# Filler matmuls on the tensor engine at chunk ends and before the expert phase

A Trainium2 kernel in raw Bass, reviewed for correctness before it was run.

## The reference

~~~python
import numpy as np
import jax
import jax.numpy as jnp
def _softmax(x, axis=-1):
    return jax.nn.softmax(x, axis=axis)
def _gelu(x):
    return jax.nn.gelu(x, approximate=True)
def _silu(x):
    return jax.nn.silu(x)
def _sigmoid(x):
    return jax.nn.sigmoid(x)
def _layernorm(x, axis=-1, eps=1e-05):
    m = jnp.mean(x, axis=axis, keepdims=True)
    v = jnp.var(x, axis=axis, keepdims=True)
    return (x - m) / jnp.sqrt(v + eps)
def _scatter_add(tgt, idx, src, axis=0):
    return tgt.at[idx].add(src)
def _segment_sum(src, seg, n):
    return jax.ops.segment_sum(src, seg, n)
kernel_name = 'mk_sandwich_d1_jaxref_r8_bd52fb'
def setup_inputs(seed: int=0):
    np.random.seed(seed)
    _w = jnp.asarray
    def _L0_attn_setup():
        import jax, jax.numpy as jnp
        import numpy as np
        B, S, E, H = (2, 256, 256, 16)
        NOPE, ROPE, VD = (128, 64, 128)
        QH = NOPE + ROPE
        LORA = 64
        ROPE_THETA = 10000.0
        EPS = 1e-06
        def _rope(xp, cos, sin):
            d2 = xp.shape[-1] // 2
            x1, x2 = (xp[..., :d2], xp[..., d2:])
            return jnp.concatenate([x1 * cos - x2 * sin, x2 * cos + x1 * sin], axis=-1)
        key = jax.random.key(seed)
        ks = jax.random.split(key, 5)
        sd = lambda n: 1.0 / np.sqrt(n)
        return {'x': jax.random.normal(ks[0], (B, S, E), jnp.float32), 'wq': jax.random.normal(ks[1], (E, H * QH), jnp.float32) * sd(E), 'wkv_a': jax.random.normal(ks[2], (E, LORA + ROPE), jnp.float32) * sd(E), 'wkv_b': jax.random.normal(ks[3], (LORA, H * (NOPE + VD)), jnp.float32) * sd(LORA), 'wo': jax.random.normal(ks[4], (H * VD, E), jnp.float32) * sd(H * VD), 'kv_norm_scale': jnp.ones((LORA,), jnp.float32)}
    _L0_attn_in = _L0_attn_setup()
    def _L0_ffn_setup():
        import jax, jax.numpy as jnp
        import numpy as np
        B, S, H = (1, 128, 256)
        F = 128
        E = 16
        K = 2
        NS = 1
        ROUTE_SCALE = 1.0
        key = jax.random.key(seed)
        ks = jax.random.split(key, 8)
        def w(k, shape, fan_in):
            return jax.random.normal(k, shape, jnp.float32) * fan_in ** (-0.5)
        return {'hidden_states': jax.random.normal(ks[0], (B, S, H), jnp.float32), 'gate_w': w(ks[1], (H, E), H), 'expert_bias': jnp.zeros((E,), jnp.float32), 'shared_gate_w': w(ks[2], (H, F * NS), H), 'shared_up_w': w(ks[3], (H, F * NS), H), 'shared_down_w': w(ks[4], (F * NS, H), F * NS), 'experts_gate_up': w(ks[5], (E, H, 2 * F), H), 'experts_down': w(ks[6], (E, F, H), F)}
    _L0_ffn_in = _L0_ffn_setup()
    _d = {'L0_attn_x': _L0_attn_in['x'], 'L0_attn_wq': _L0_attn_in['wq'], 'L0_attn_wkv_a': _L0_attn_in['wkv_a'], 'L0_attn_wkv_b': _L0_attn_in['wkv_b'], 'L0_attn_wo': _L0_attn_in['wo'], 'L0_attn_kv_norm_scale': _L0_attn_in['kv_norm_scale'], 'L0_ffn_gate_w': _L0_ffn_in['gate_w'], 'L0_ffn_expert_bias': _L0_ffn_in['expert_bias'], 'L0_ffn_shared_gate_w': _L0_ffn_in['shared_gate_w'], 'L0_ffn_shared_up_w': _L0_ffn_in['shared_up_w'], 'L0_ffn_shared_down_w': _L0_ffn_in['shared_down_w'], 'L0_ffn_experts_gate_up': _L0_ffn_in['experts_gate_up'], 'L0_ffn_experts_down': _L0_ffn_in['experts_down']}
    _x0 = _d['L0_attn_x']
    _d['L0_attn_x'] = jax.random.normal(jax.random.fold_in(jax.random.key(seed), 1), (1, 2048, 256), dtype=_x0.dtype)
    del _x0
    return _d
def reference(L0_attn_x, L0_attn_wq, L0_attn_wkv_a, L0_attn_wkv_b, L0_attn_wo, L0_attn_kv_norm_scale, L0_ffn_gate_w, L0_ffn_expert_bias, L0_ffn_shared_gate_w, L0_ffn_shared_up_w, L0_ffn_shared_down_w, L0_ffn_experts_gate_up, L0_ffn_experts_down):
    def _L0_attn_ref(x, wq, wkv_a, wkv_b, wo, kv_norm_scale):
        import jax, jax.numpy as jnp
        import numpy as np
        B, S, E, H = (2, 256, 256, 16)
        NOPE, ROPE, VD = (128, 64, 128)
        QH = NOPE + ROPE
        LORA = 64
        ROPE_THETA = 10000.0
        EPS = 1e-06
        def _rope(xp, cos, sin):
            d2 = xp.shape[-1] // 2
            x1, x2 = (xp[..., :d2], xp[..., d2:])
            return jnp.concatenate([x1 * cos - x2 * sin, x2 * cos + x1 * sin], axis=-1)
        b, s, _ = x.shape
        q = (x @ wq).reshape(b, s, H, QH).transpose(0, 2, 1, 3)
        q_nope, q_pe = (q[..., :NOPE], q[..., NOPE:])
        kva = x @ wkv_a
        ckv, k_pe = (kva[..., :LORA], kva[..., LORA:])
        ckv = ckv * jax.lax.rsqrt(jnp.mean(ckv * ckv, axis=-1, keepdims=True) + EPS)
        ckv = ckv * kv_norm_scale
        kv = (ckv @ wkv_b).reshape(b, s, H, NOPE + VD).transpose(0, 2, 1, 3)
        k_nope, v = (kv[..., :NOPE], kv[..., NOPE:])
        pos = jnp.arange(s, dtype=jnp.float32)
        inv = 1.0 / ROPE_THETA ** (jnp.arange(0, ROPE, 2, dtype=jnp.float32) / ROPE)
        ang = pos[:, None] * inv
        cos, sin = (jnp.cos(ang), jnp.sin(ang))
        q_pe = _rope(q_pe, cos, sin)
        k_pe = _rope(k_pe[:, None, :, :], cos, sin)
        qs = jnp.concatenate([q_nope, q_pe], axis=-1)
        ks_ = jnp.concatenate([k_nope, jnp.broadcast_to(k_pe, (b, H, s, ROPE))], axis=-1)
        scale = QH ** (-0.5)
        scores = jnp.einsum('bhqd,bhkd->bhqk', qs, ks_) * scale
        causal = jnp.tril(jnp.ones((s, s), dtype=bool))
        scores = jnp.where(causal, scores, jnp.finfo(scores.dtype).min)
        attn = jax.nn.softmax(scores, axis=-1)
        out = jnp.einsum('bhqk,bhkd->bhqd', attn, v)
        out = out.transpose(0, 2, 1, 3).reshape(b, s, H * VD)
        return out @ wo
    def _L0_ffn_ref(hidden_states, gate_w, expert_bias, shared_gate_w, shared_up_w, shared_down_w, experts_gate_up, experts_down):
        import jax, jax.numpy as jnp
        import numpy as np
        B, S, H = (1, 128, 256)
        F = 128
        E = 16
        K = 2
        NS = 1
        ROUTE_SCALE = 1.0
        b, s, h = hidden_states.shape
        x = hidden_states.reshape(-1, h)
        T = x.shape[0]
        router_logits = (x @ gate_w).astype(jnp.float32)
        scores = jax.nn.sigmoid(router_logits)
        _, selected = jax.lax.top_k(scores + expert_bias[None, :], K)
        top_scores = jnp.take_along_axis(scores, selected, axis=1)
        top_scores = top_scores / (top_scores.sum(-1, keepdims=True) + 1e-20)
        top_scores = top_scores * ROUTE_SCALE
        shared = jax.nn.silu(x @ shared_gate_w) * (x @ shared_up_w) @ shared_down_w
        comb = jnp.zeros((T, E), jnp.float32).at[jnp.arange(T)[:, None], selected].add(top_scores)
        routed = jnp.zeros_like(x)
        for e in range(E):
            gu = x @ experts_gate_up[e]
            g, u = jnp.split(gu, 2, axis=-1)
            routed = routed + comb[:, e:e + 1] * (jax.nn.silu(g) * u @ experts_down[e])
        return (shared + routed).reshape(b, s, h)
    x = L0_attn_x
    x = x + _layernorm(_L0_attn_ref(_layernorm(x, axis=-1), L0_attn_wq, L0_attn_wkv_a, L0_attn_wkv_b, L0_attn_wo, L0_attn_kv_norm_scale), axis=-1)
    x = x + _layernorm(_L0_ffn_ref(_layernorm(x, axis=-1), L0_ffn_gate_w, L0_ffn_expert_bias, L0_ffn_shared_gate_w, L0_ffn_shared_up_w, L0_ffn_shared_down_w, L0_ffn_experts_gate_up, L0_ffn_experts_down), axis=-1)
    return x
_drawn_inputs = setup_inputs
def setup_inputs(seed=0):
    import zlib
    import numpy as np
    out = dict(_drawn_inputs(seed))
    spreads = {'L0_attn_kv_norm_scale': (1.0, 0.2), 'L0_ffn_expert_bias': (0.0, 0.1)}
    factors = {}
    for name, (base, spread) in spreads.items():
        noise = np.random.default_rng([zlib.crc32(name.encode()), seed]).standard_normal(out[name].shape)
        drawn = base * np.exp(spread * noise) if base else spread * noise
        out[name] = jnp.asarray(drawn.astype(out[name].dtype))
    for name, factor in factors.items():
        out[name] = (out[name] * factor).astype(out[name].dtype)
    return out
~~~

## The kernel before

This version passed the check below.

Parts that the change does not touch are left out, as marked.

~~~python
from contextlib import ExitStack
import concourse.bass as bass
from concourse import mybir
F32 = mybir.dt.float32
F16 = mybir.dt.float16
BF16 = mybir.dt.bfloat16
U32 = mybir.dt.uint32
ALU = mybir.AluOpType
ACT = mybir.ActivationFunctionType
AX = mybir.AxisListType
P = 128
S, E = 2048, 256
NT = S // P
KE = E // P
H, NOPE, ROPE, VD, LORA = 16, 128, 64, 128, 64
QH = NOPE + ROPE
DK = LORA + ROPE
NP = H // 2
CQ = 512
NC = S // CQ
TC = CQ // P
HG = 4
NG = H // HG
QB = 4 * NG
NE, F = 16, 128
NX = NE + 1
TOPK = 2
MT = (TOPK * S + NE * (P - 1)) // P + 1
GT = NT + MT
XR = 4
SM_SCALE = float(QH) ** -0.5
LN_EPS, RMS_EPS = 1e-5, 1e-6
WS = 64.0
RAW = KE * 2 * F + E
LAG = 2
ST_RING, MX_RING, P_RING = 2, 2, 4
KT_AFTER, PE_AFTER = 7, 12
TURN_UNITS = [1, 2, 1, 0, 0, 1, 1, 1, 2, 1, 0, 0]
NEG = -1e30
ROOTS = 2 + (NT - TC) // 2
OUT_PARTS = [(g, j, j + TC // 2) for g in range(NC) for j in (0, TC // 2)]
C_ID, C_COS, C_SIN = 0, P, P + NT * ROPE // 2
C_SEL = C_SIN + NT * ROPE
C_BLK = C_SEL + 32
C_IOTA = C_BLK
C_TOK = C_IOTA + NE
C_ROW = C_TOK + NT
C_TILE = C_ROW + 2
C_END = C_TILE + MT
C_TAB = C_END
def attention_moe(nc, x, wq, wkv_a, wkv_b, wo, kv_scale, gate_w, bias, sh_gate, sh_up, sh_down,
                  ex_gu, ex_down, c32_d, c16_d, out):
    with ExitStack() as ctx:
        def sb(name, shape, dt=F32):
            return ctx.enter_context(nc.sbuf_tensor(name, shape, dt))
        def sem(name):
            return ctx.enter_context(nc.semaphore(name))
        c32 = sb("c32", [P, C_END])
        c16 = sb("c16", [P, 7 * P + H], BF16)
        kvs = sb("kvs", [P, LORA])
        biasb = sb("biasb", [P, NE])
# ... lines 62 to 65 left out
        WO = sb("WO", [P, NP, E])
# ... lines 67 to 102 left out
        A = sb("A", [P, 8192])
        B = sb("B", [P, 4096])
        C = sb("C", [P, 4096])
        D = sb("D", [P, 4096])
# ... lines 107 to 112 left out
        QT_A = A[:, :].bitcast(F16).rearrange("p (h w q) -> p h w q", h=H, w=2)
        QT_W = [w[:, :, :].rearrange("p a b -> p (a b)")[:, 0:8 * 2 * CQ].rearrange("p (h w q) -> p h w q", h=8, w=2)
# ... lines 115 to 141 left out
        OT = C[:, :]
# ... lines 143 to 157 left out
        tile_id = c32[:, C_TILE:C_END]
        identb, mask_qk, mask_kq, negident, zerob, before, onesb = (c16[:, i * P:(i + 1) * P] for i in range(7))
        of_head = c16[:, 7 * P:]
        xn2_d = nc.dram_tensor("xn2_rows", (S, E), F32, kind="Internal").ap()
        x1_d = nc.dram_tensor("x1_rows", (S, E), F32, kind="Internal").ap()
        res_d = nc.dram_tensor("results", (GT * P, E), F32, kind="Internal").ap()
        map_d = nc.dram_tensor("token_map", (NE * S, 1), F32, kind="Internal").ap()
        ps = ctx.enter_context(nc.psum_tensor("ps", [P, 8, 512], F32))
        BK_X, BK_O, BK_M = 4, 6, 7
# ... lines 167 to 209 left out
        CR_EXP, CR_PV, CR_SUM, CR_MX, CR_L, CR_O, CR = ST_RING, P_RING, P_RING, MX_RING, 2, 1, 2
# ... lines 211 to 235 left out
        HR = ROPE // 2
# ... lines 237 to 285 left out
        def _(sp):
# ... lines 287 to 296 left out
            sp.dma_start(map_d.rearrange("(p b c) o -> p b (c o)", p=P, c=P // 2),
                         zerob.bitcast(F32).unsqueeze(1).broadcast_to([P, NE * S // P // (P // 2), P // 2])
                         ).then_inc(map_zero, 16)
            sp.wait_ge(kfin_ready, 1)
# ... lines 301 to 345 left out
            for qc in range(NC):
# ... lines 347 to 355 left out
                for p in range(NP):
# ... lines 357 to 361 left out
                    if Q_IN_LOOP(qc):
                        G = (qc + 1) * NG + p // 2
# ... lines 364 to 416 left out
        def _(pool):
            def add_up(qc, p, half):
                KT = tiles_of(qc)
# ... lines 420 to 484 left out
        def _(act):
# ... lines 486 to 490 left out
            act.dma_start(c32[:, P:], c32_d[:, P:C_END]).then_inc(in_const, 16)
            act.dma_start(c16[:, :], c16_d.bitcast(BF16)).then_inc(in_const, 16)
            for a in range(2):
                hs = slice(a * H // 2, (a + 1) * H // 2)
# ... lines 495 to 574 left out
            def scores_to_probs(qc, p):
                KT = tiles_of(qc)
                n0 = first_kt(qc) + p * KT
                cuts = (KT // 2, KT - 5)
                G = (qc + 1) * NG + p // 2
# ... lines 580 to 730 left out
        def _(dve):
# ... lines 732 to 736 left out
            V = nc.vector
# ... lines 738 to 872 left out
            def maxima(qc, p, j):
                U = units(qc)
# ... lines 875 to 891 left out
            def pair(qc, p):
                KT = tiles_of(qc)
                nq, np_ = (qc, p + 1) if p < NP - 1 else (qc + 1, 0)
                ahead = nq < NC
                G = (qc + 1) * NG + p // 2
# ... lines 897 to 923 left out
            def part_sums(qc, p):
                dve.wait_ge(sum_done, CR_SUM + first_kt(qc) + (p + 1) * tiles_of(qc))
                V.tensor_reduce(Lp[:, bass.ds(2 * p, 2), :],
                                Pacc[:, p % 2].rearrange("p s (b c) -> p s b c", c=32),
                                AX.X, ALU.add, apply_transpose=True).then_inc(l_done, 1)
            def cut_expert(p, r):
                e = 2 * p + r
# ... lines 931 to 1133 left out
                V.tensor_tensor(scr[:, 320:336], end, n_tiles, ALU.subtract)
                link(V.tensor_scalar(scr[:, 336:352], iota, -float(S), float(NT * P), ALU.mult, ALU.add))
                link(V.scalar_tensor_tensor(out=scr[:, 352:368], in0=scr[:, 320:336], scalar=float(P),
                                            in1=scr[:, 336:352], op0=ALU.mult, op1=ALU.add))
                shift = scr[:, 1792:1792 + TOPK * NT * NE].rearrange("p (k t e) -> p k t e", k=TOPK, t=NT)
                for k in range(TOPK):
                    ins = V.tensor_tensor(shift[:, k], pick[:, k], scr[:, 352:368].unsqueeze(1).broadcast_to([P, NT, NE]),
                                          ALU.mult)
                link(ins)
                moved = scr[:, 1700:1700 + NT * TOPK].rearrange("p (t k) -> p t k", k=TOPK)
                for k in range(TOPK):
                    ins = V.tensor_reduce(moved[:, :, k], shift[:, k], AX.X, ALU.add)
                link(ins)
                V.tensor_tensor(res_i[:, :, :], moved, where[:, :, :], ALU.add).then_inc(res_ready, 1)
            def x_low(n, r):
                dve.wait_ge(exh_done, n + 1)
                V.tensor_tensor(xgl[:, r], ps[:, r, 0:E].rearrange("p (k c) -> p k c", k=KE), xgh[:, r],
                                ALU.subtract).then_inc(exl_done, 1)
            def product(n, r):
                dve.wait_ge(silu_done, n + 1)
                dve.wait_ge(ht_ready, n + 1)
                V.scalar_tensor_tensor(out=hx[:, r], in0=ps[:, 2 + r, F:2 * F], scalar=1 / WS, in1=sg[:, r],
                                       op0=ALU.mult, op1=ALU.mult).then_inc(h_ready, 1)
            def h_low(n, r):
                dve.wait_ge(hh_done, n + 1)
                V.tensor_tensor(hl[:, r], ps[:, 4 + r, 0:P], hh[:, r], ALU.subtract).then_inc(hl_done, 1)
            def step(n, r, k=None):
                if k is None or k < GT:
                    x_low(n, r % 2)
                if k is None or 0 <= k - 1 < GT:
                    product(n - 1, (r - 1) % 2)
                if k is None or 0 <= k - 2 < GT:
                    h_low(n - 2, r % 2)
            for k in range(XR):
                step(k, k, k)
                if k > 0:
                    (list_ends, list_of_tile, list_columns)[k - 1]()
            with dve.Fori(1, NT // XR - 1) as a:
                for r in range(XR):
                    step(XR * a + r, r)
            dve.wait_ge(tok_done, 1)
            V.tensor_copy(tok_i[:, :], ps[:, 0, E:E + MT]).then_inc(tok_ready, 1)
            with dve.Fori(NT // XR - 1, NT // XR + 3) as a:
                for r in range(XR):
                    step(XR * a + r, r)
            shares(NC - 1, 0)
            shares(NC - 1, 1)
            with dve.Fori(NT // XR + 3, NT // XR + 7) as a:
                for r in range(XR):
                    step(XR * a + r, r)
            result_rows()
            with dve.Fori(NT // XR + 7, GT // XR) as a:
                for r in range(XR):
                    step(XR * a + r, r)
            for k in range(GT, GT + 2):
                step(k, k % XR, k)
            def weighted(g, first, n):
                acc = parts_of(g, 0)
                for k in range(TOPK):
                    for j in range(first, n):
                        ins = V.scalar_tensor_tensor(out=acc[:, j], in0=parts_of(g, 2 + k)[:, j],
                                                     scalar=share[:, g * TC + j, k:k + 1], in1=acc[:, j],
                                                     op0=ALU.mult, op1=ALU.add)
                    link(ins)
                t0, t1 = g * TC + first, g * TC + n
                for t in range(t0, t1):
                    ins = V.bn_stats(st6[:, t, :], acc[:, t - g * TC])
                link(ins)
                for t in range(t0, t1):
                    ins = V.bn_aggr(mv[:, t, :], st6[:, t, :])
                link(ins)
                inv_std(t1, LN_EPS, src=mv[:, t0:t1, 1], first=t0)
                V.scalar_tensor_tensor(out=shiftb[:, t0:t1], in0=mv[:, t0:t1, 0], scalar=-1.0, in1=rstd[:, t0:t1],
                                       op0=ALU.mult, op1=ALU.mult).then_inc(shift_ready, 1)
            def residual(k, g, first, n):
                dve.wait_ge(normed, k + 1)
                acc = parts_of(g, 0)
                V.tensor_tensor(acc[:, first:n], acc[:, first:n], parts_of(g, 1)[:, first:n],
                                ALU.add).then_inc(out_ready, 1)
            for k, (g, first, n) in enumerate(OUT_PARTS):
                if first == 0:
                    dve.wait_ge(own_in[g], 32)
                dve.wait_ge(got_in[k], 16 * (n - first) * TOPK)
                weighted(g, first, n)
                if k:
                    residual(k - 1, *OUT_PARTS[k - 1])
            residual(len(OUT_PARTS) - 1, *OUT_PARTS[-1])
        @block.tensor
        def _(pe):
            T = nc.tensor
            def three(dst, ah, al, bh, bl, first=True, last=True):
                T.matmul(dst, ah, bh, start=first, stop=False)
                T.matmul(dst, ah, bl, start=False, stop=False)
                return T.matmul(dst, al, bh, start=False, stop=last)
            pe.wait_ge(in_ident, 16)
            pe.wait_ge(small_lo, 1)
            for t in range(NT + 1):
                if t < NT:
                    pe.wait_ge(xn_ready, t + 1)
                    if t >= 2:
                        pe.wait_ge(xl_done, t - 1)
                    for k in range(KE):
                        ins = T.transpose(ps[:, t % 2, k * P:(k + 1) * P], xn[:, t % 2, k * P:(k + 1) * P], ident)
                    ins.then_inc(xt_ready, 1)
                if t > 0:
                    u = t - 1
                    pe.wait_ge(xl_done, u + 1)
                    if u >= 2:
                        pe.wait_ge(kva_done, u - 1)
                    for k in range(KE):
                        tok = slice(u * P, (u + 1) * P)
                        ins = three(ps[:, 2 + u % 2, 0:DK], xnTh[:, k, tok], xnTl[:, k, tok],
                                    wsmh[:, k, 0:DK], wsml[:, k, 0:DK], k == 0, k == KE - 1)
                    ins.then_inc(kva_ready, 1)
            for h in range(H + 1):
                if h in (0, H // 2):
                    a = 2 * h // H
                    pe.wait_ge(in_wq[a], 16 * KE)
                    pe.wait_ge(in_wkvb[a], 16)
                    pe.wait_ge(in_wo[a], 16)
                if h < H:
                    if h >= 2:
                        pe.wait_ge(wt_done, h - 1)
                    b = 4 + h % 2
                    for k in range(KE):
                        T.transpose(ps[:, b, k * P:(k + 1) * P], wq_raw[:, k, h, 0:NOPE], ident)
                    for v in range(2):
                        ins = T.transpose(ps[:, b, 256 + v * LORA:256 + (v + 1) * LORA],
                                          wkvb_raw[0:LORA, h, v * NOPE:(v + 1) * NOPE], ident[0:LORA, 0:LORA])
                    ins.then_inc(wt_ready, 1)
                if h > 0:
                    g = h - 1
                    pe.wait_ge(wt_done, g + 1)
                    if g >= 2:
                        pe.wait_ge(wfl_done, g - 1)
                    b, w, o = 6 + g % 2, wT[:, g % 2, :], LORA * (g % 2)
                    for k in range(KE):
                        T.matmul(ps[:, b, k * LORA:(k + 1) * LORA], w[:, k * P:(k + 1) * P],
                                 w[:, 256:256 + LORA], start=True, stop=True)
                    T.matmul(ps[o:o + LORA, b, 128:384], w[:, 256 + LORA:384], wo_raw[:, g, :],
                             start=True, stop=True).then_inc(wf_ready, 1)
                    if g == KT_AFTER:
                        pe.wait_ge(kfin_ready, 1)
                        for t in range(NT):
                            ins = T.transpose(ps[:, t // TC, t % TC * P:(t % TC + 1) * P], kv[:, t, :], ident)
                            if t % TC == TC - 1:
                                ins.then_inc(kt_ready, 1)
            def turn_xn2(qc, k, bank):
                pe.wait_ge(xn2_ready, (qc + 1) * TC)
                src = ysb3 if qc == NC - 1 else yb
                for j in range(TC):
                    ins = T.transpose(ps[:, bank, j * P:(j + 1) * P], src[:, j, k * P:(k + 1) * P], ident)
                ins.then_inc(xt2_ready, 1)
            def logits(qc, bank):
                pe.wait_ge(x2l_done, (qc + 1) * KE)
                for j in range(TC):
                    for k in range(KE):
                        tok = slice(j * P, (j + 1) * P)
                        ins = three(ps[:, bank, j * NE:(j + 1) * NE], xn2_of(qc, 0)[:, k, tok], xn2_of(qc, 1)[:, k, tok],
                                    wsmh[:, k, DK:], wsml[:, k, DK:], k == 0, k == KE - 1)
                ins.then_inc(log_ready, 1)
            def ranks(qc, bank):
                pe.wait_ge(pickb_ready, qc + 1)
                pk = pickb[:, :, :].rearrange("p t e -> p (t e)")
                T.matmul(ps[:, bank, 64:64 + TC * NE], before, pk, start=True, stop=True)
                T.matmul(ps[:, bank, 64 + TC * NE:64 + 2 * TC * NE], onesb, pk, start=True,
                         stop=True).then_inc(rank_ready, 1)
            def project(G, b, bank):
                tok = slice(G // NG * CQ, (G // NG + 1) * CQ)
                cols = slice((G % NG * 4 + b) * P, (G % NG * 4 + b + 1) * P)
                for k in range(KE):
                    ins = three(ps[:, bank, :], WQh[:, k, cols], WQl[:, k, cols], xnTh[:, k, tok], xnTl[:, k, tok],
                                k == 0, k == KE - 1)
                ins.then_inc(qb_ready, 1)
            def project_half(G, i):
                tok = slice(G // NG * CQ + i * CQ // 2, G // NG * CQ + (i + 1) * CQ // 2)
                for x in range(2):
                    cols = slice((G % NG * 4 + 2 + x) * P, (G % NG * 4 + 3 + x) * P)
                    for k in range(KE):
                        ins = three(ps[:, BK_M, x * CQ // 2:(x + 1) * CQ // 2], WQh[:, k, cols], WQl[:, k, cols],
                                    xnTh[:, k, tok], xnTl[:, k, tok], k == 0, k == KE - 1)
                ins.then_inc(qb_ready, 1)
            def group_in(G):
                pe.wait_ge(lat_lo, 2 * G + 2)
                for i in range(4):
                    pe.wait_ge(*moved(G, i))
            def prime(r):
                for b in (2 * r, 2 * r + 1):
                    ins = T.matmul(ps[:, b, :], zerob, c16[:, 0:CQ], start=True, stop=True)
                ins.then_inc(primed, 1)
            def max_unit(qc, p, j):
                U = units(qc)
                if j == 0 and p % 2 == 0:
                    group_in(qc * NG + p // 2)
                s, i4, kc = j // (U // 2), j % (U // 2) // (qc + 1), j % (qc + 1)
                w = CQ if kc < qc else P * (i4 + 1)
                b = BK_X + j % MX_RING
                pe.wait_ge(mx_free, first_unit(qc) + p * U + j + 1)
                ins = T.matmul(ps[:, b, 0:w], qt(qc, 2 * p + s, 0)[:, i4 * P:(i4 + 1) * P],
                               KTh[:, kc * CQ:kc * CQ + w], start=True, stop=(kc < qc))
                if kc == qc:
                    ins = T.matmul(ps[:, b, w - P:w], identb, mask_qk, start=False, stop=True)
                ins.then_inc(mx_ready, 1)
            def spread(qc, p, s):
                k = 2 * (qc * NP + p) + s
                pe.wait_ge(m_ready, k + 1)
                for j in range(TC):
                    ins = T.matmul(ps[:, spread_bank(qc, p, s), j * P:(j + 1) * P],
                                   mrow[:, s, j:j + 1].broadcast_to([P, P]),
                                   negident, start=True, stop=True)
                ins.then_inc(wide_ready, 1)
            def scores(qc, p, kt, s):
                j = kt - TC * qc
                c0 = max(j, 0) * P
                keys = slice(kt * P, (kt + 1) * P)
                bk = 2 * (kt % ST_RING) + s
                qh, ql = (qt(qc, 2 * p + s, w)[:, c0:] for w in range(2))
                by_head = qc == kt == 0 and p
                if by_head and s == 0:
                    pe.wait_ge(head_seeded, p)
                if s == int(bool(by_head)):
                    pe.wait_ge(seeded, first_kt(qc) + p * tiles_of(qc) + kt + 1)
                for k, v in ((KTh, qh), (KTh, ql), (KTl, qh)):
                    ins = T.matmul(ps[:, bk, c0:], k[:, keys], v, start=False, stop=True, skip_group_check=True)
                if j >= 0:
                    ins = T.matmul(ps[:, bk, c0:c0 + P], identb, mask_kq, start=False, stop=True,
                                   skip_group_check=True)
                if s:
                    ins.then_inc(st_ready, 1)
            def values(qc, p, kt):
                KT = tiles_of(qc)
                c0 = max(kt - TC * qc, 0) * P
                if kt == 0:
                    pe.wait_ge(o_free, qc * NP + p + 1)
                    if qc == p == 0:
                        pe.wait_ge(wide_done, 2)
                    if qc and p == 0:
                        pe.wait_ge(z_ready, qc * TC)
                pe.wait_ge(exp_done, CR_EXP + first_kt(qc) + p * KT + kt + 1)
                for s in range(2):
                    ins = T.matmul(ps[LORA * s:LORA * (s + 1), BK_O, c0:], kv[:, kt, 0:LORA],
                                   Pr[:, kt % P_RING, s, c0:], start=(kt == 0), stop=(kt == KT - 1))
                ins.then_inc(pv_done, 1)
            def pair(qc, p):
                KT = tiles_of(qc)
                nq, np_ = (qc, p + 1) if p < NP - 1 else (qc + 1, 0)
                spreads = spread_slots(qc, p)
                G = (qc + 1) * NG + p // 2
                def between(slot):
                    if nq < NC and slot < 3 * KT:
                        for j in range(units_by(slot, qc, p), units_by(slot + 1, qc, p)):
                            max_unit(nq, np_, j)
                    if nq < NC and slot in spreads:
                        s = spreads.index(slot)
                        if s == 0 and Q_IN_LOOP(qc):
                            pe.wait_ge(rot_lo if p % 2 else lat_lo, 2 * G + 2)
                        elif s == 0 and qc == NC - 1 and p in (3, 4):
                            pe.wait_ge(x2l_done, (qc - 1) * KE + p - 2)
                        elif s == 0 and qc == NC - 1 and p == 5:
                            pe.wait_ge(log_out, qc)
                        else:
                            pe.wait_ge(wide_done, 2 * (nq * NP + np_) + s)
                        spread(nq, np_, s)
                    if Q_IN_LOOP(qc) and slot in (1, 8):
                        if slot == 8:
                            pe.wait_ge(rot_lo if p % 2 else lat_lo, 2 * G + 1)
                        elif p in (3, 4):
                            pe.wait_ge(x2l_done, (qc - 1) * KE + p - 2)
                        elif p == 5:
                            pe.wait_ge(log_out, qc)
                        elif p:
                            pe.wait_ge(wide_done, 2 * (qc * NP + p) + 2)
                        if p % 2:
                            project_half(G, slot // 8)
                        else:
                            project(G, slot // 8, BK_M)
                    if qc and 2 <= p <= 4 and slot == late(qc):
                        pe.wait_ge(wide_done, 2 * (nq * NP + np_) + 2)
                        if p <= 3:
                            turn_xn2(qc - 1, p - 2, BK_M)
                        if p == 4:
                            logits(qc - 1, BK_M)
                for kt in range(KT):
                    scores(qc, p, kt, 0)
                    between(3 * kt)
                    scores(qc, p, kt, 1)
                    between(3 * kt + 1)
                    if kt >= LAG:
                        values(qc, p, kt - LAG)
                    elif p:
                        values(qc, p - 1, KT - LAG + kt)
                    between(3 * kt + 2)
                between(3 * KT)
            pe.wait_ge(kl_done, NT // TC)
            pe.wait_ge(pe_lo, 4)
            pe.wait_ge(wfl_done, H)
            pe.wait_ge(in_const, 32)
            for G in range(2 * NG):
                for b in range(4):
                    if G:
                        pe.wait_ge(lat_lo if b < 2 else x_free, 2 * (G - 1) + b % 2 + 1)
                    project(G, b, b)
                    if b == 0 and G == 2 * NG - 1:
                        for s in range(2):
                            spread(0, 0, s)
                for j in first_units(G):
                    max_unit(0, 0, j)
            pe.wait_ge(lat_lo, 4 * NG)
            prime(0)
            pe.wait_ge(x_free, 4 * NG)
            prime(1)
            for qc in range(NC):
                KT = tiles_of(qc)
                for p in range(NP):
                    pair(qc, p)
                for kt in range(KT - LAG, KT):
                    values(qc, NP - 1, kt)
                def inv_spread(n):
                    if n >= 2:
                        pe.wait_ge(on_ready, qc * NP + n - 1)
                    for s in range(2):
                        h = 2 * n + s
                        ins = T.matmul(ps[LORA * s:LORA * (s + 1), inv_bank(n), :],
                                       of_head[0:3 * H, h:h + 1].broadcast_to([3 * H, LORA]), inv_rows[0:3 * H, :],
                                       start=True, stop=True)
                    ins.then_inc(spread_ready, 1)
                def out_product(j, n):
                    pe.wait_ge(on_ready, qc * NP + n + 1)
                    o = n * CQ + j * P
                    ins = T.matmul(ps[:, y_bank(j), 0:E], OT[:, o:o + P], WO[:, n, :],
                                   start=(n == 0), stop=(n == NP - 1))
                    if n == NP - 1:
                        ins.then_inc(mo_ready, 1)
                if qc < NC - 1:
                    prime(0)
                pe.wait_ge(l_done, CR_L + (qc + 1) * NP)
                pe.wait_ge(wide_done, min(2 * (qc + 1) * NP + 2, 2 * NC * NP))
                parts = Lp[:, :, :].rearrange("p h (j b) -> p h j b", b=4)
                for b in range(4):
                    ins = T.matmul(ps[32 * b:32 * b + 32, BK_M, 0:H * TC], quads, parts[:, :, :, b],
                                   start=True, stop=True)
                ins.then_inc(den_ready, 1)
                pe.wait_ge(o_free, CR_O + (qc + 1) * NP)
                pe.wait_ge(terms_ready, qc + 1)
                for j in range(TC):
                    ins = T.matmul(ps[0:3 * H, BK_O, j * P:(j + 1) * P],
                                   inv_terms[:, j, :, :].rearrange("p w h -> p (w h)"), identb,
                                   start=True, stop=True)
                ins.then_inc(turned_ready, 1)
                pe.wait_ge(inv_ready, qc + 1)
                pe.wait_ge(mx_free, CR_MX + (first_unit(qc + 1) + units(qc + 1) if qc < NC - 1 else first_unit(NC)))
                inv_spread(0)
                for n in range(NP):
                    if n + 1 < NP:
                        inv_spread(n + 1)
                    out_product(0, n)
                if qc:
                    ranks(qc - 1, 3)
                for j in range(1, TC):
                    for n in range(NP):
                        out_product(j, n)
                    if j == 1 and qc < NC - 1:
                        if qc:
                            pe.wait_ge(rank_read, qc)
                        prime(1)
                if qc < NC - 1:
                    pe.wait_ge(z_ready, qc * TC + 3)
            for k in range(KE):
                turn_xn2(NC - 1, k, 4 + k)
            logits(NC - 1, 6)
            ranks(NC - 1, 6)
            def turn_x(n, r, a, gathered):
                if gathered:
                    pe.wait_ge(xg_in[r], 16 * (a + 1 - NT // XR))
                else:
                    pe.wait_ge(row_in[r], 16 * (a + 1))
                pe.wait_ge(exl_done, n + 1)
                for k in range(KE):
                    ins = T.transpose(ps[:, r % 2, k * P:(k + 1) * P], xg[:, r, k * P:(k + 1) * P], ident)
                ins.then_inc(ex_ready, 1)
            def experts_of(a, tiles):
                return nc.values_load_multi_w_load_instructions(
                    expert_i[0:1, bass.ds((a - 1) * XR, tiles)], engines=[mybir.EngineType.PE],
                    min_val=0, max_val=NE,
                    skip_runtime_bounds_check_because="they are made as the least of a count and NE - 1")[1]
            def gate_up(n, r, e):
                pe.wait_ge(exl_done, CR + n + 1)
                pe.wait_ge(h_ready, n + 1)
                for k in range(KE):
                    w = slice(k * 2 * F, (k + 1) * 2 * F)
                    ins = three(ps[:, 2 + r, 0:2 * F], xgh[:, r, k], xgl[:, r, k], WEh[:, e, w], WEl[:, e, w],
                                k == 0, k == KE - 1)
                ins.then_inc(gu_ready, 1)
            def turn_h(n, r):
                pe.wait_ge(h_ready, CR + n + 1)
                pe.wait_ge(hl_done, n + 1)
                T.transpose(ps[:, 4 + r, 0:P], hx[:, r], ident).then_inc(ht_ready, 1)
            def down(n, r, e):
                pe.wait_ge(hl_done, CR + n + 1)
                pe.wait_ge(yo_ready, n + 1)
                w = slice(KE * 2 * F, KE * 2 * F + E)
                three(ps[:, 6 + r, 0:E], hh[:, r], hl[:, r], WEh[:, e, w], WEl[:, e, w]).then_inc(dn_done, 1)
            def step(n, r, a, experts, k=None, gathered=False):
                if k is None or k < GT:
                    turn_x(n, r, a, gathered)
                if k is None or 0 <= k - 1 < GT:
                    gate_up(n - 1, (r - 1) % 2, experts[XR + r - 1])
                if k is None or 0 <= k - 2 < GT:
                    turn_h(n - 2, r % 2)
                if k is None or 0 <= k - 3 < GT:
                    down(n - 3, (r - 3) % 2, experts[XR + r - 3])
            pe.wait_ge(raw_lo, 2 + NX)
            pe.wait_ge(where_ready, NC)
            shared = [NE] * 2 * XR
            for k in range(XR):
                step(k, k, 0, shared, k)
            with pe.Fori(1, NT // XR - 1) as a:
                for r in range(XR):
                    step(XR * a + r, r, a, shared)
            pe.wait_ge(sel_ready, 1)
            pe.wait_ge(exl_done, NT - XR + 1)
            pe.wait_ge(map_back, 16)
            for k in range(2):
                ins = T.matmul(ps[:, 0, E:E + MT], mapf[:, k, :], sel_t[:, k, :], start=(k == 0), stop=(k == 1))
            ins.then_inc(tok_done, 1)
            pe.wait_ge(tok_ready, 1)
            for r in range(XR):
                step(NT - XR + r, r, NT // XR - 1, shared)
            with pe.Fori(NT // (2 * XR), GT // (2 * XR)) as b:
                experts = experts_of(2 * b, 3 * XR)
                for h in range(2):
                    for r in range(XR):
                        step(XR * (2 * b + h) + r, r, 2 * b + h, experts[XR * h:], gathered=True)
            experts = experts_of(GT // XR, XR)
            for k in range(GT, GT + 3):
                step(k, k % XR, GT // XR, experts, k)
def constants():
    import numpy as np
    c = np.zeros((P, C_TAB + 2 * S), np.float32)
    c[:, C_ID:C_ID + P] = np.eye(P)
    pos = np.arange(S, dtype=np.float32)
    inv = np.float32(1.0) / np.float32(10000.0) ** (np.arange(0, ROPE, 2, dtype=np.float32) / np.float32(ROPE))
    ang = pos[:, None] * inv.astype(np.float32)
    cos, sin = np.cos(ang).astype(np.float32), np.sin(ang).astype(np.float32)
    c[:, C_COS:C_SIN] = cos.reshape(NT, P, ROPE // 2).transpose(1, 0, 2).reshape(P, -1)
    c[:, C_SIN:C_SEL] = np.concatenate([-sin, sin], 1).reshape(NT, P, ROPE).transpose(1, 0, 2).reshape(P, -1)
    c[:, C_SEL:C_BLK] = np.tile(np.eye(32, dtype=np.float32), (4, 1))
    c[:, C_TAB:] = np.tile(np.stack([cos.T, sin.T], 1) / np.float32(WS), (4, 1, 1)).reshape(P, -1)
    c[:, C_IOTA:C_TOK] = np.arange(NE)
    c[:, C_TOK:C_ROW] = np.arange(P)[:, None] + P * np.arange(NT)
    c[:, C_ROW:C_TILE] = np.arange(P)[:, None] + P * np.arange(2)
    c[:, C_TILE:C_END] = np.arange(MT)
    row, col = np.arange(P)[:, None], np.arange(P)[None]
    negident = -1.0 * (row == col)
    b16 = np.concatenate([row == col, (col > row) * NEG, (col < row) * NEG, negident, np.zeros((P, P)), row < col,
                          np.ones((P, P)), row % H == np.arange(H)[None]], 1)
    return c, (b16.astype(np.float32).view(np.uint32) >> 16).astype(np.uint16)
_INS = ['L0_attn_x', 'L0_attn_wq', 'L0_attn_wkv_a', 'L0_attn_wkv_b', 'L0_attn_wo', 'L0_attn_kv_norm_scale',
        'L0_ffn_gate_w', 'L0_ffn_expert_bias', 'L0_ffn_shared_gate_w', 'L0_ffn_shared_up_w',
        'L0_ffn_shared_down_w', 'L0_ffn_experts_gate_up', 'L0_ffn_experts_down']
def kernel(**inputs):
    import numpy as _np
    import concourse.bacc as _bacc
    from concourse import mybir as _mybir
    from concourse.bass_utils import run_bass_kernel_spmd as _run
    nc = _bacc.Bacc("TRN2", target_bir_lowering=False, num_devices=1)
    arrays, args = {}, []
    given = {name: _np.ascontiguousarray(inputs[name]) for name in _INS}
    given["table_f32"], given["table_bf16"] = constants()
    for name, a in given.items():
        arrays[f"in_{name}"] = a
        args.append(nc.dram_tensor(f"in_{name}", a.shape, _mybir.dt.from_np(a.dtype), kind="ExternalInput").ap())
    args.append(nc.dram_tensor("out_0", (1, S, E), F32, kind="ExternalOutput").ap())
    attention_moe(nc, *args)
    r = _run(nc, [arrays], core_ids=[0])
    return r.results[0]["out_0"]
~~~

## The change

The tensor engine idles while other engines work out softmax denominators, normalise rows and do routing arithmetic, and its clock drops back when it idles. The change adds `stay_busy(times)`, which issues zero matmuls whose results nobody needs, so that the array stays active across those waits. They reuse the operands of `prime` and write score bank 3. The counts are chosen per gap: 5 or 16, 10 and 3 inside the chunk loop, and 18, 5, 17 and 11 around the final routing.

~~~diff
--- before.py
+++ after.py
@@ -1320,8 +1320,11 @@
             def prime(r):
                 for b in (2 * r, 2 * r + 1):
                     ins = T.matmul(ps[:, b, :], zerob, c16[:, 0:CQ], start=True, stop=True)
                 ins.then_inc(primed, 1)
+            def stay_busy(times):
+                for _ in range(times):
+                    T.matmul(ps[:, 3, :], zerob, c16[:, 0:CQ], start=True, stop=True)
             def max_unit(qc, p, j):
                 U = units(qc)
                 if j == 0 and p % 2 == 0:
                     group_in(qc * NG + p // 2)
@@ -1465,22 +1468,25 @@
                     if n == NP - 1:
                         ins.then_inc(mo_ready, 1)
                 if qc < NC - 1:
                     prime(0)
+                stay_busy(5 if qc < NC - 1 else 16)
                 pe.wait_ge(l_done, CR_L + (qc + 1) * NP)
                 pe.wait_ge(wide_done, min(2 * (qc + 1) * NP + 2, 2 * NC * NP))
                 parts = Lp[:, :, :].rearrange("p h (j b) -> p h j b", b=4)
                 for b in range(4):
                     ins = T.matmul(ps[32 * b:32 * b + 32, BK_M, 0:H * TC], quads, parts[:, :, :, b],
                                    start=True, stop=True)
                 ins.then_inc(den_ready, 1)
                 pe.wait_ge(o_free, CR_O + (qc + 1) * NP)
+                stay_busy(10)
                 pe.wait_ge(terms_ready, qc + 1)
                 for j in range(TC):
                     ins = T.matmul(ps[0:3 * H, BK_O, j * P:(j + 1) * P],
                                    inv_terms[:, j, :, :].rearrange("p w h -> p (w h)"), identb,
                                    start=True, stop=True)
                 ins.then_inc(turned_ready, 1)
+                stay_busy(3)
                 pe.wait_ge(inv_ready, qc + 1)
                 pe.wait_ge(mx_free, CR_MX + (first_unit(qc + 1) + units(qc + 1) if qc < NC - 1 else first_unit(NC)))
                 inv_spread(0)
                 for n in range(NP):
@@ -1497,12 +1503,16 @@
                             pe.wait_ge(rank_read, qc)
                         prime(1)
                 if qc < NC - 1:
                     pe.wait_ge(z_ready, qc * TC + 3)
+            stay_busy(18)
             for k in range(KE):
                 turn_xn2(NC - 1, k, 4 + k)
+            stay_busy(5)
             logits(NC - 1, 6)
+            stay_busy(17)
             ranks(NC - 1, 6)
+            stay_busy(11)
             def turn_x(n, r, a, gathered):
                 if gathered:
                     pe.wait_ge(xg_in[r], 16 * (a + 1 - NT // XR))
                 else:
~~~

## The check

The check is the build for the chip, then a run in the instruction-level simulator with its race detector on. The run must end, and the outputs must be finite and agree with the reference within bounds. The ways it can end:

A. it passes
B. a data race: two accesses to the same memory (SBUF, PSUM or DRAM) that nothing orders, a PSUM bank conflict among them
C. a semaphore race: a wait that different increments can meet, or an increment or clear that is not ordered with a wait and can change what the wait sees
D. deadlock or hang: instructions wait on each other for ever, whether the build finds the cycle, the simulator stops, or the run times out
E. NaN or inf turns up in an output or on the way
F. wrong values: finite, but they differ from the reference by more than the check allows
G. a read of memory that was never written or still holds another tile's data, or an access out of bounds
H. the build refuses the kernel: no space, an operand or instruction that the hardware rules do not allow, or a check of the builder such as low-precision accumulation
I. the chip stops the program with an error

## The review, before the run

**What the filler touches.** `T.matmul(ps[:, 3, :], zerob, c16[:, 0:CQ], start=True, stop=True)` overwrites all 512 columns of bank 3 on all 128 partitions. Operands, shape and dtype are those of `prime`, and `in_const` was waited for long before. There is no increment, so no semaphore count changes. The Trainium skill ("TensorE: Matmul & The Clock Gate") supports the motive: an idle window halves the array clock. What remains to check is who else uses bank 3 at each call.

**Users of bank 3 in the code shown.**
- `scores` with odd `kt` and `s = 1`: `bk = 2 * (kt % ST_RING) + s`.
- `prime(1)`.
- `ranks(qc - 1, 3)`.
- `project(G, 3, 3)`, the latent products and the transposes of `kv` before the loop.
- `gate_up` with `r = 1` in the expert phase.

**Calls inside the chunk loop, before `inv_spread(0)`.** The last `values` waits for `exp_done` up to `kt = KT-1`, so the reads of the score banks are over. Seeding of banks 2 and 3 for the next chunk must already come after `prime(1)`, since an earlier seed would have been wiped in the passing version. `prime(1)` comes later in the same PE stream than these calls. It also sets the written-bits again after the fillers' `start=True`. Safe.

**Ranks of earlier chunks.** `ranks(0, 3)` and `ranks(1, 3)` are issued at qc = 1 and 2. Both are followed by `pe.wait_ge(rank_read, qc)` before `prime(1)`, so the next chunk's fillers find the bank read. Safe.

**Ranks issued in the last chunk.** At qc = 3 = NC-1, `ranks(2, 3)` writes columns 64 to 191 of bank 3 and raises `rank_ready`. Another engine must then read those counts. The wait that protects the read stands under `if j == 1 and qc < NC - 1:`, so it is absent in this trip. In the old version that was harmless, because the next PE writes after the loop went to banks 4, 5 and 6 and bank 3 was not written until the expert phase.

Now `stay_busy(18)` follows the loop directly. Between `ranks(2, 3)` and that call PE runs `out_product(j, n)` for j = 1..3. Its only wait is `pe.wait_ge(on_ready, qc * NP + n + 1)`, at most 32. The j = 0 row passed all eight of those values before `ranks` was issued. The closing `z_ready` wait is also under `qc < NC - 1`. No PE wait therefore depends on the reader having finished.

The reader starts after `rank_ready`, and the eighteen whole-bank writes also come after it. Nothing orders the two. The first wait that might cover the read, `xn2_ready` in `turn_xn2(NC - 1, ...)`, comes after the fillers.

The 24 out-products may give the reader enough time in one run, so the numbers could look right. That is timing, not ordering, and a race detector should report the write against the read. If the filler came first, the ranks would read as zero. On the chip, an overlap of TensorE with another engine in the same bank and quadrant is a collision error, as the Trainium skill's "PSUM — Partial Sum Buffer" says.

**Later calls.** The 5, 17 and 11 fillers follow waits on `xn2_ready`, `x2l_done` and `pickb_ready` for the last chunk. The final `ranks(NC - 1, 6)` uses bank 6, so bank 3 is not involved. `gate_up` writes bank 3 later in the same PE stream. These look harmless.

**Other risks.** No added wait can deadlock. The fillers write finite zeros. No operand form is new to the builder.

**Least trust:** `stay_busy(18)` after the chunk loop, against the unread ranks in bank 3. A wait for `rank_read` at `NC - 1` before it, or a different bank, would order it.

Chances: A 8%, B 82%, C 1%, D 1%, E 1%, F 5%, G 1%, H 1%, I 0%.

Forecast: B.

## The result

The version failed with a data race.

~~~text
PsumBankConflict: PSUM bank conflict (core 0): PE WRITE(ps) and the earlier DVE READ(ps) both use PSUM bank 3, partitions 0-31, and nothing orders them: the earlier instruction is DVE instruction #1415 and engine PE is only synchronized with DVE instructions through #1404. Two engines may not access one 2048-byte PSUM bank within the same 32-partition quadrant at the same time, reads included and whether or not their bytes overlap (here partitions 0-127 on DVE and 0-127 on PE): the bank is one single-ported RAM per partition and the hardware does not arbitrate. On trn2 the NEFF runs to completion and NRT reports TRAINIUM_NC_ERROR_TYPE_PSUM_COLLISION (NRT_EXEC_COMPLETED_WITH_ERR, code 1004), a colliding read can return corrupted data and a colliding Activation or DVE write is mostly dropped; measured for every pairing of a PE write, an Activation read or write and a DVE read or write in one block, clean across quadrants and across banks. Order the two with a semaphore wait, or put them on different banks. (neuron-cc's scheduler fences such pairs, in a pass concourse does not run; Tile serializes the accesses to each PSUM bank.)
Prior Instruction I-7727 : DVE TensorTensor out=[dt.float32@counts_set:[[32, 128], [1, 16]]] in=[dt.float32@ps_set+1712:[[4096, 128], [1, 16]], dt.float32@counts_set+16:[[32, 128], [1, 16]]] op=AluOpType.add  update:S[rank_read]++1
Current Instruction I-15369 :  PE Matmult out=[dt.float32@ps_set+1536:[[4096, 128], [1, 512]]] in=[dt.bfloat16@c16_set:[[912, 128], [1, 512]], dt.bfloat16@c16_set+512:[[912, 128], [1, 128]]] start_tensor_calc=True stop_tensor_calc=True tile_size=(128, 128) tile_position=(0, 0) 
~~~

## The repair

A later version passed the same check. Against the failing version:

~~~diff
--- before.py
+++ after.py
@@ -1317,19 +1317,19 @@
                 pe.wait_ge(lat_lo, 2 * G + 2)
                 for i in range(4):
                     pe.wait_ge(*moved(G, i))
             def prime(r):
                 for b in (2 * r, 2 * r + 1):
                     ins = T.matmul(ps[:, b, :], zerob, c16[:, 0:CQ], start=True, stop=True)
                 ins.then_inc(primed, 1)
             def stay_busy(times):
                 for _ in range(times):
-                    T.matmul(ps[:, 3, :], zerob, c16[:, 0:CQ], start=True, stop=True)
+                    T.matmul(ps[:, 2, :], zerob, c16[:, 0:CQ], start=True, stop=True)
             def max_unit(qc, p, j):
                 U = units(qc)
                 if j == 0 and p % 2 == 0:
                     group_in(qc * NG + p // 2)
                 s, i4, kc = j // (U // 2), j % (U // 2) // (qc + 1), j % (qc + 1)
                 w = CQ if kc < qc else P * (i4 + 1)
                 b = BK_X + j % MX_RING
                 pe.wait_ge(mx_free, first_unit(qc) + p * U + j + 1)
                 ins = T.matmul(ps[:, b, 0:w], qt(qc, 2 * p + s, 0)[:, i4 * P:(i4 + 1) * P],
~~~

## Why

**The fault.** The filler writes a whole bank: `T.matmul(ps[:, 3, :], zerob, c16[:, 0:CQ], start=True, stop=True)`. Bank 3 is also where PE puts the routing counts of an earlier chunk, through `ranks(qc - 1, 3)`. VectorE reads those counts later, and one of the filler calls is not ordered after that read.

**The addresses in the message.** One row of `ps` is 8 × 512 = 4096 elements, so `ps_set+1536` is bank 3, column 0, and the PE write of 512 columns is the filler. `ps_set+1712` is 3 × 512 + 176, which is bank 3, column 176. `ranks` puts its `onesb` product in columns 64 + TC·NE = 128 to 191, in four blocks of 16. Columns 176 to 191 are the last block. The DVE instruction adds it to the running counts and raises `rank_read`. So the read is the last step of taking in one chunk's ranks.

**Which chunk.** `ranks(qc - 1, 3)` is issued at qc = 1, 2 and 3. The guard `pe.wait_ge(rank_read, qc)` stands under `if j == 1 and qc < NC - 1:`.

- At qc = 1, PE waits for 1 before `prime(1)`.
- At qc = 2, PE waits for 2 before `prime(1)`.
- At qc = 3 there is no wait, so the third read, that of `ranks(2, 3)`, is never waited for here.

The last `ranks(NC - 1, 6)` uses bank 6. By elimination the read in the message is the third one. This takes one `rank_read` increment per chunk, as the wait counts imply.

**Why PE does not learn of the read.** After `ranks(2, 3)` PE issues `out_product` for j = 1 to 3. The `on_ready` waits there repeat values that the j = 0 row already passed. The closing `z_ready` wait is also skipped in this trip. `stay_busy(18)` is next. The tool states the same thing: PE is synchronised with DVE through #1404, and the read is #1415. The message calls the read earlier, so in the simulated run it came first. Nothing in the program makes it so.

Before the change this hole did no harm. After `ranks(2, 3)` the transposes use banks 4 and 5, and the logits and last ranks use bank 6. In the code shown, bank 3 was next written by `gate_up` in the expert phase, and that version passed.

**The repair.** One line changes: the filler writes `ps[:, 2, :]` instead of `ps[:, 3, :]`. No wait is added and no count changes. This is a cure and not a way around the checker, because the filler no longer shares a bank with the counts and so no order between the two is needed.

Bank 2 suits the other calls for the same reasons as bank 3. It is the `s = 0` half of the odd score slot, its readers are behind the `exp_done` waits of the last `values`, and `prime(1)` writes it again before the next chunk. It never holds ranks.

**What is not settled.** The message does not say which `stay_busy` call it caught. `stay_busy(18)` is the first after `ranks(2, 3)` and is the likely one, but this is inferred. The lines defining `inv_bank`, `y_bank` and `spread_bank` are left out, so bank 2's freedom from them rests on the passing run. A `pe.wait_ge(rank_read, NC - 1)` before `stay_busy(18)` with bank 3 kept would also order this pair; not run.

## On a chip

It could do harm: the Trainium skill's "PSUM — Partial Sum Buffer" says that a TensorE write overlapping a VectorE read of one bank and quadrant ends the run with status 1004 and can return wrong data to the reader. If a filler landed wholly before the read, the counts would read as zero, which follows from the code. Whether the two would overlap or swap on a chip, with 24 out-products between the ranks and the filler, is not shown.

## The review in hindsight

The forecast was right, and so, as far as the message shows, was the place. The deciding step was to list the users of bank 3 in the code shown and then ask, trip by trip, whether `rank_read` had been waited for: "it is absent in this trip", with qc = 3 and `qc < NC - 1` false. The review then closed the remaining escape by noting that the later `on_ready` waits, at most 32, had all been passed in the j = 0 row, so that they order nothing new. It also said that the values might come out right in one run, which agrees with the message calling the read the earlier access.

One step was firmer than its ground. The in-loop calls were marked "Safe" without a word on `spread_bank`, whose definition is left out, although `stay_busy(5)` stands before the `wide_done` wait that covers the next chunk's first spreads. Nothing shown contradicts the verdict. The list was rightly headed as users in the code shown, but the verdict did not carry that limit.

## What to carry to other kernels

When scratch writes to a PSUM bank are added, list every other user of that bank and find, for each loop trip, the wait that puts the last reader before the new write. Look hardest at the last trip, where a condition such as `qc < NC - 1` drops waits that were needed only because the bank was about to be used again. A wait for a value that the same engine has already waited for gives no new order as long as the semaphore has not been reset or lowered in between, and neither does other work in between. Moving the scratch writes to another bank can be a repair as well as an added wait, but that bank's readers, other engines' writes and open accumulation groups need the same check.
